# A change to a kernel

A Trainium2 kernel in raw Bass. Each change is traced through the code before it is run; then its result is given, and at the end why.

## The kernel

This version passes the check below. Parts that the changes do not touch are left out, as marked.

~~~python
from contextlib import ExitStack
import concourse.bass as bass
from concourse import mybir
F32 = mybir.dt.float32
F32R = mybir.dt.float32r
I32 = mybir.dt.int32
ALU = mybir.AluOpType
ACT = mybir.ActivationFunctionType
AX = mybir.AxisListType
P = 128
def gated_recurrent_moe_kernel(
    nc: bass.Bass,
# ... lines 13 to 31 left out
):
    BATCH, T, H = x.shape
    REC = w_in.shape[0]
    INTER = w_mlp_gate.shape[0]
    E, _, I = Wg.shape
    IS = Sg.shape[1]
    TOK = BATCH * T
    NT = TOK // P
    BT = 4
    BLK = BT * P
    NB = TOK // BLK
    RC = REC // P
    IC = INTER // P
    EC = -(-I // P)
    SC = -(-IS // P)
    IR = IS - P
# ... lines 48 to 63 stand in the diff
        def sem(name):
            return ctx.enter_context(nc.semaphore(name))
# ... lines 66 to 72 stand in the diff
        keep = sb("keep", [P, NB + 1])
        tiny = sb("tiny", [P, 3])
# ... lines 75 to 88 left out
        up_lo = sb("up_lo", [P, E, 2 * I], F32R)
        wd_sb = sb("wd_sb", [P, E, EC * P])
        mv = sb("mv", [P, NT, 2])
        std = sb("std", [P, NT])
        rstd = sb("rstd", [P, NT])
        msq = sb("msq", [P, NT])
        rms1 = sb("rms1", [P, NT])
        r1 = sb("r1", [P, NT])
# ... lines 97 to 113 left out
        slot_i = sb("slot_i", [P, 2, NT], I32)
        expert_f = sb("expert_f", [P, TILES])
        expert_i = sb("expert_i", [P, TILES], I32)
        h_tok = sb("h_tok", [P, BT, P])
# ... lines 118 to 135 left out
        s_tok = results[:, 0 : NT * P].rearrange("p (t d) -> p t d", d=P)
# ... lines 137 to 140 left out
        r2 = sb("r2", [P, BT])
        h2_tok = sb("h2_tok", [P, BT, P])
        squares = h2_tok
        h2_hi = sb("h2_hi", [P, BLK], F32R)
        h2_lo = sb("h2_lo", [P, BLK], F32R)
        xT = (results[:, 3 * BLK : 4 * BLK], results[:, 4 * BLK : 5 * BLK])
        xe_hi = part_hi[:, 0 : 2 * P].rearrange("p (k d) -> p k d", d=P)
        xe_lo = part_lo[:, 0 : 2 * P].rearrange("p (k d) -> p k d", d=P)
        actT = rec_room[:, 0 : 2 * EC * P].rearrange("p (k d) -> p k d", k=2)
# ... lines 150 to 156 stand in the diff
        ]
        def carve(base, at, shape):
# ... lines 159 to 161 left out
            flat = base[:, at[0] : at[0] + size]
            at[0] += size
            assert at[0] <= base.shape[1]
# ... lines 165 to 180 left out
        room = sb("room", [P, ROOM])
# ... lines 182 to 187 left out
        x_sb = carve(room, early, [P, NT, P])
        logit = carve(room, routing, [P, NT, E])
        first = carve(room, routing, [P, NT, E])
        second = carve(room, routing, [P, NT, E])
        scratch = carve(room, routing, [P, NT, E])
        chosen = carve(room, routing, [P, E, NT])
        ranked = carve(room, routing, [P, 2, E * NT])
        ranks = ranked[:, 0, :].rearrange("p (e t) -> p e t", t=NT)
        count = ranked[:, 1, :].rearrange("p (e t) -> p e t", t=NT)
        steps = carve(room, routing, [P, E, NT])
        offset = carve(room, routing, [P, E, NT])
# ... lines 199 to 205 stand in the diff
        small_loaded = sem("small_loaded")
        mlp_loaded = sem("mlp_loaded")
        shared_loaded = sem("shared_loaded")
        up_loaded = sem("up_loaded")
# ... lines 210 to 216 stand in the diff
        std_done = sem("std_done")
# ... lines 218 to 223 left out
        x_tok_done = sem("x_tok_done")
# ... lines 225 to 255 left out
        chosen_done = sem("chosen_done")
# ... lines 257 to 263 stand in the diff
        hT_lo_done = sem("hT_lo_done")
# ... lines 265 to 272 left out
        y_done = sem("y_done")
        proj_done = sem("proj_done")
        mid_done = sem("mid_done")
# ... lines 276 to 284 left out
        sh_out_done = sem("sh_out_done")
# ... lines 286 to 292 stand in the diff
        e_up_done = sem("e_up_done")
        e_silu_done = sem("e_silu_done")
        e_act_done = sem("e_act_done")
        e_actT_done = sem("e_actT_done")
# ... lines 297 to 303 stand in the diff
        silu_f_done = sem("silu_f_done")
# ... lines 305 to 311 left out
        def _(sp):
            def load_quarter(n):
                sp.dma_start(x_sb[:, n * QT : (n + 1) * QT, :], xt[:, n * QT : (n + 1) * QT, :]).then_inc(
# ... lines 315 to 318 left out
            sp.dma_start(raw_a[:, :, :], w_a.rearrange("(c p) h -> p c h", p=P)).then_inc(rec_loaded, 16)
            sp.dma_start(raw_rec[:, 0:RC, :], w_in.rearrange("(c p) h -> p c h", p=P)).then_inc(rec_loaded, 16)
            sp.dma_start(raw_rec[:, RC:, :], w_gate.rearrange("(c p) h -> p c h", p=P)).then_inc(rec_loaded, 16)
            sp.dma_start(ln1[:, :], ln1_w.rearrange("(p o) -> p o", o=1)).then_inc(small_loaded, 16)
            sp.dma_start(ln2[:, :], ln2_w.rearrange("(p o) -> p o", o=1)).then_inc(small_loaded, 16)
            for c in range(RC):
                sp.dma_start(ap_sb[:, c : c + 1], a_param[c * P : (c + 1) * P].rearrange("(p o) -> p o", o=1)).then_inc(
                    small_loaded, 16
                )
            sp.dma_start(raw_router[:, :], gate_w).then_inc(small_loaded, 16)
            load_quarter(2)
            load_quarter(3)
            sp.dma_start(raw_out[:, :], w_out).then_inc(out_loaded, 16)
            sp.dma_start(raw_down[:, :], w_mlp_down).then_inc(out_loaded, 16)
            sp.dma_start(raw_mlp[:, 0:IC, :], w_mlp_gate.rearrange("(c p) h -> p c h", p=P)).then_inc(mlp_loaded, 16)
            sp.dma_start(raw_mlp[:, IC:, :], w_mlp_up.rearrange("(c p) h -> p c h", p=P)).then_inc(mlp_loaded, 16)
            sp.wait_ge(pads_ready, 2)
            for src, at in ((Sg[:, 0:P], 0), (Su[:, 0:P], P), (Su[:, P:], 2 * P), (Sg[:, P:], 2 * P + GATES)):
                sp.dma_start(raw_shared[:, at : at + src.shape[1]], src).then_inc(shared_loaded, 16)
            sp.dma_start(sd_sb[:, 0, :], Sd[0:P, :]).then_inc(shared_loaded, 16)
            sp.dma_start(sd_sb[0:IR, 1, :], Sd[P:IS, :]).then_inc(shared_loaded, 16)
            sp.dma_start(raw_up[:, :, 0:I], Wg.rearrange("e h i -> h e i")).then_inc(up_loaded, 16)
            sp.dma_start(raw_up[:, :, I:], Wu.rearrange("e h i -> h e i")).then_inc(up_loaded, 16)
            for c in range(EC):
                n = min(P, I - c * P)
# ... lines 344 to 381 stand in the diff
                sp.wait_ge(gated_done, f + 1)
                store(f)
            for f in range(NB - 2, NB):
                sp.wait_ge(last_gated_done, f - (NB - 3))
                store(f)
# ... lines 387 to 393 stand in the diff
            pool.memset(rank_of[:, :, :], 0.0).then_inc(const_step, 1)
            pool.memset(raw_shared[:, 2 * P :], 0.0).then_inc(pads_ready, 1)
            pool.memset(wd_sb[:, :, (EC - 1) * P :], 0.0).then_inc(pads_ready, 1)
            pool.wait_ge(const_step, 4)
            pool.affine_select(
                out=ident[:, :], in_=ident[:, :], compare_op=ALU.not_equal, fill=1.0, base=0,
                pattern=[[-1, P]], channel_multiplier=1,
            ).then_inc(consts_ready, 1)
            pool.affine_select(
                out=below[:, :], in_=below[:, :], compare_op=ALU.is_gt, fill=0.0, base=0,
                pattern=[[1, P]], channel_multiplier=-1,
# ... lines 405 to 413 left out
            pool.memset(keep[:, 1 : NB : 2], 1.0).then_inc(consts_ready, 1)
# ... lines 415 to 419 left out
            def up_weight_lo(e):
                pool.wait_ge(up_hi_done, e + 1)
                pool.tensor_tensor(up_lo[:, e, :], raw_up[:, e, :], up_hi[:, e, :].bitcast(F32), ALU.subtract).then_inc(up_lo_done, 1)
            weight_lo(0)
            weight_lo(1)
            for e in range(4):
                up_weight_lo(e)
            pool.wait_ge(shared_split, 1)
            pool.tensor_tensor(sh_lo[:, :], raw_shared[:, :], sh_hi[:, :].bitcast(F32),
                               ALU.subtract).then_inc(shared_split, 1)
            weight_lo(2)
# ... lines 431 to 452 stand in the diff
                pool.wait_ge(s_done, f + 2)
                pool.tensor_tensor(got[0][:, rows, :], got[1][:, rows, :], s_tok[:, rows, :], ALU.mult).then_inc(
                    product_done, 1
                )
                pool.wait_ge(product_done, f + 1)
# ... lines 458 to 465 stand in the diff
        @block.tensor
        def _(pe):
# ... lines 468 to 480 left out
            turn_weights(turned, [raw_a[:, c, j * P : (j + 1) * P] for j in range(RC) for c in range(RC)]).then_inc(
# ... lines 482 to 488 left out
            router_banks = (bytok, pair[2][:, 0, :])
            logits_ps = pair[2][:, 1, 0 : NT * E].rearrange("p (t e) -> p t e", e=E)
            def turn_x(b):
                pe.wait_ge(xn_done, b + 1)
# ... lines 493 to 499 stand in the diff
                for k in range(BT):
                    last = pe.matmul(logits_ps[:, b * BT + k, :], xT[b % 2][:, k * P : (k + 1) * P],
                                     raw_router[:, :], start=True, stop=True)
                last.then_inc(logits_done, 1)
            def turn_h(b):
                pe.wait_ge(h_done, b + 1)
                for k in range(BT):
                    last = pe.transpose(turned[:, k * P : (k + 1) * P], h_tok[:, k, :], ident[:, :])
# ... lines 508 to 517 left out
            def project(b):
                pe.wait_ge(y_done, b + 1)
                if not (isinstance(b, int) and b == 0):
                    pe.wait_ge(shared_done, b)
                for c in range(RC):
                    for k in range(BT):
                        last = pe.matmul(bytok[:, k * P : (k + 1) * P], y[:, c, k * P : (k + 1) * P], wout_t[:, c, :],
                                         start=(c == 0 and k == 0), stop=(c == RC - 1), skip_group_check=True)
                last.then_inc(proj_done, 1)
            def turn_block_x(b):
                pe.wait_ge(x_tok_done, b + 1)
# ... lines 529 to 531 left out
            def shared_up(b, ahead):
                pe.wait_ge(xT_lo_done, b + 1)
                for c in range(SC):
                    pe.wait_ge((t_decay_done, x_in_done)[c], b + 1 + min(ahead, 1))
# ... lines 536 to 594 left out
            def run_block(b, ahead=2, before=1, projected=0):
                if not projected:
                    project(b)
                after = b if before else None
                if not before:
                    rank_tokens()
                    pe.wait_ge(wT_taken, 4)
                    pe.wait_ge(scaled_done, 2)
                if ahead:
                    pe.wait_ge(hT_lo_done, b + 2)
                    rec_pair(0, after)
                if not before:
                    pe.wait_ge(ranks_taken, 1)
                turn_block_x(b)
                if ahead:
                    rec_pair(1, after)
                    rec_pair(2, after)
                if not before:
                    pe.wait_ge(shared_split, 2)
                    pe.wait_ge(w_lo_done, 4)
                if before and not ahead:
                    mlp_down(b - 1)
                shared_up(b, ahead)
                if before and ahead:
                    mlp_down(b - 1, middle=lambda: turn_h2(b))
                else:
                    turn_h2(b)
                if not ahead:
                    shared_down(b)
                mlp_up(b, ahead, shared_end=ahead)
# ... lines 625 to 627 left out
            for b in range(NB):
# ... lines 629 to 631 left out
                if b == 0:
                    pe.wait_ge(w_lo_done, 2)
                    pe.wait_ge(hT_lo_done, 1)
# ... lines 635 to 647 left out
            pe.wait_ge(router_xT_taken, NB)
            rec_chunk(2, 0)
            pe.wait_ge(logits_taken, 1)
            rec_chunk(2, 1).then_inc(pair_done, 1)
# ... lines 652 to 670 stand in the diff
                    dst = pair[j % 2][:, g, 0:I]
                    hi = hi_flat[:, bass.ds(e * (2 * I) + g * I, I)]
                    lo = lo_flat[:, bass.ds(e * (2 * I) + g * I, I)]
                    pe.matmul(dst, xe_hi[:, j % 2, :], hi, start=True, stop=False)
                    pe.matmul(dst, xe_hi[:, j % 2, :], lo, start=False, stop=False)
# ... lines 676 to 695 stand in the diff
            e_turn(0, 0)
# ... lines 697 to 699 left out
            def e_step(i, j):
# ... lines 701 to 721 stand in the diff
            mlp_down(NB - 1, alone=True)
        @block.scalar
        def _(act):
            def root_of_variance(n):
                act.wait_ge(stats_done, n + 1)
                some = slice(n * QT, (n + 1) * QT)
                act.activation(std[:, some], mv[:, some, 1], ACT.Sqrt, bias=tiny[:, 0:1]).then_inc(std_done, 1)
            def root_of_mean_square(n):
                act.wait_ge(msq_done, n + 1)
                some = slice(n * QT, (n + 1) * QT)
                act.activation(rms1[:, some], msq[:, some], ACT.Sqrt, bias=tiny[:, 1:2]).then_inc(rms1_done, 1)
            def take(dst, src, scale=1.0):
                return act.activation(dst.rearrange("p a b -> p (a b)"), src, ACT.Copy, scale=scale)
            def take_x(b):
# ... lines 736 to 738 left out
                act.activation(xT[b % 2], (bytok[:, :], pair[2][:, 0, :])[b % 2], ACT.Copy).then_inc(router_xT_taken, 1)
            def h_hi(b):
                act.wait_ge(hT_done, b + 1)
                act.activation(hT_hi[:, :], turned[:, :], ACT.Copy).then_inc(hT_hi_done, 1)
# ... lines 743 to 750 left out
            take(wa_t[:, :, :], turned[:, :]).then_inc(waT_taken, 1)
# ... lines 752 to 818 left out
            def run_block(b, ahead=2, first=0):
                q = b * PAIRS + 3
                mid_squares(b)
                block_x_hi(b)
                if ahead:
                    rec_decay(b + 1, q)
                if ahead:
                    rec_x_in(q)
                if first:
                    experts_gap()
                mid_root(b)
                if ahead:
                    rec_root(b + 1)
                for n in range(SC):
                    take_silu(b, n, q + 3 * min(ahead, 1) + n)
                    if n == 0:
                        act.wait_ge(h2T_done, b + 1)
                        act.activation(h2_hi[:, :], turned[:, :], ACT.Copy).then_inc(h2_hi_done, 1)
                        if ahead:
                            rec_gate(q)
                if not ahead:
                    take_shared(b)
                    silu_final(NB - 3)
                    silu_final(NB - 2)
                for n in range(SC, SC + IC):
                    take_silu(b, n, q + 3 * min(ahead, 1) + n)
                    if n == SC + 1:
                        if ahead:
                            take_shared(b)
                        if ahead > 1:
                            h_hi(b + 2)
# ... lines 850 to 876 left out
            def experts_gap():
# ... lines 878 to 899 stand in the diff
            e_copy(0, 0)
            def e_step(i, j):
# ... lines 902 to 924 stand in the diff
            silu_final(NB - 1)
        @block.vector
        def _(dve):
            def flat(ap):
                return ap.rearrange("p a b -> p (a b)")
            def each(ap):
                return ap.unsqueeze(2).to_broadcast([P, NT, E])
# ... lines 932 to 934 left out
            def statistics(n):
                dve.wait_ge(x_loaded[n], 16)
                for t in range(n * QT, (n + 1) * QT):
                    dve.bn_stats(st6[:, t, :], x_sb[:, t, :]).then_inc(stats_step, 1)
# ... lines 939 to 942 left out
            def scales(n):
                some = slice(n * QT, (n + 1) * QT)
                dve.wait_ge(std_done, n + 1)
                dve.reciprocal(rstd[:, some], std[:, some]).then_inc(rstd_done, 1)
                dve.wait_ge(rstd_done, 2 * n + 1)
                dve.tensor_tensor(msq[:, some], mv[:, some, 1], rstd[:, some], ALU.mult).then_inc(rstd_done, 1)
                dve.wait_ge(rstd_done, 2 * n + 2)
                dve.tensor_tensor(msq[:, some], msq[:, some], rstd[:, some], ALU.mult).then_inc(msq_done, 1)
            def h_scales(n):
                some = slice(n * QT, (n + 1) * QT)
                dve.wait_ge(rms1_done, n + 1)
# ... lines 954 to 960 stand in the diff
                dve.wait_ge(xT_hi_done, b + 1)
                dve.tensor_tensor(part_lo[:, :], turned[:, :], part_hi[:, :].bitcast(F32), ALU.subtract).then_inc(
                    xT_lo_done, 1
                )
# ... lines 965 to 971 stand in the diff
                dve.tensor_tensor(hT_lo[:, :], turned[:, :], hT_hi[:, :].bitcast(F32), ALU.subtract).then_inc(
                    hT_lo_done, 1
                )
            def make_decay(b):
                dve.wait_ge(t_decay_done, b + 1)
                dve.tensor_scalar(decay[:, :, :], t_decay[:, :, :], 0.5, 0.5, ALU.mult, ALU.add).then_inc(decay_done, 1)
            def make_square(b):
                dve.wait_ge(decay_done, b + 1)
                dve.tensor_tensor(square[:, :, :], decay[:, :, :], decay[:, :, :], ALU.mult).then_inc(square_done, 1)
            def make_rest(b):
                dve.wait_ge(square_done, b + 1)
                dve.tensor_scalar(rest[:, :, :], square[:, :, :], -1.0, 1.0, ALU.mult, ALU.add).then_inc(rest_done, 1)
            def make_feed(b):
                dve.wait_ge(x_in_done, b + 1)
                dve.wait_ge(root_done, b + 1)
                dve.tensor_tensor(feed[:, :, :], root[:, :, :], x_in[:, :, :], ALU.mult).then_inc(feed_done, 1)
            def scan(b):
                dve.wait_ge(feed_done, b + 1)
                dve.wait_ge(carry_done, b + 1)
                for c in range(RC):
                    dve.tensor_tensor_scan(state[:, c, :], decay[:, c, :], feed[:, c, :], carry[:, c : c + 1],
                                           ALU.mult, ALU.add).then_inc(scan_done, 1)
            def make_y(b):
                dve.wait_ge(t_gate_done, b + 1)
                dve.wait_ge(scan_done, b * RC + RC)
                dve.tensor_scalar(carry[:, :], state[:, :, BLK - 1], keep[:, bass.ds(b + 1, 1)], None,
                                  ALU.mult).then_inc(carry_done, 1)
                dve.scalar_tensor_tensor(out=flat(y[:, :, :]), in0=flat(t_gate[:, :, :]), scalar=1.0,
                                         in1=flat(state[:, :, :]), op0=ALU.add, op1=ALU.mult).then_inc(y_done, 1)
            def tokens(ap, b):
# ... lines 1002 to 1008 stand in the diff
                dve.wait_ge(r2_done, b + 1)
                for k in range(BT):
                    last = dve.tensor_scalar(h2_tok[:, k, :], s_tok[:, b * BT + k, :], r2[:, k : k + 1], None, ALU.mult)
                last.then_inc(h2_done, 1)
            def make_h2_lo(b):
                dve.wait_ge(h2_hi_done, b + 1)
                dve.tensor_tensor(h2_lo[:, :], turned[:, :], h2_hi[:, :].bitcast(F32), ALU.subtract).then_inc(
                    h2_lo_done, 1
                )
            def shared_act(b, c):
                dve.wait_ge(silu_done, b * (SC + IC) + (c + 1))
                rows = (P, IR)[c]
                dve.tensor_tensor(sh_act[0:rows, c, :], silu_b[0:rows, c, :], pair[c][0:rows, 1 - c, :],
                                  ALU.mult).then_inc(sh_act_done, 1)
            def mlp_product(b, j):
                n = SC + j
                dve.wait_ge(silu_done, b * (SC + IC) + (n + 1))
                dve.tensor_tensor(mlp_act[:, j, :], silu_b[:, n % 2, :], pair[n % 3][:, 1, :], ALU.mult).then_inc(
                    mlp_act_done, 1
                )
            def make_s(b):
                dve.wait_ge(mlp_out_done, b + 1)
                dve.tensor_tensor(tokens(s_tok, b), bytok[:, :], tokens(s_tok, b), ALU.add).then_inc(s_done, 1)
# ... lines 1032 to 1051 left out
            def choose_second():
                best_of(logit[:, :, :], m2[:, :], second[:, :, :])
                dve.tensor_tensor(chosen[:, :, :].rearrange("p e t -> p t e"), first[:, :, :], second[:, :, :],
                                  ALU.add).then_inc(chosen_done, 1)
# ... lines 1056 to 1075 left out
            def find_slots():
                done(dve.tensor_tensor(slot[:, :, :], offset[:, :, :], ranks[:, :, :], ALU.add))
                for c, one_hot in enumerate((first, second)):
                    done(dve.tensor_tensor(scratch[:, :, :], one_hot[:, :, :],
                                           slot[:, :, :].rearrange("p e t -> p t e"), ALU.mult))
                    done(dve.tensor_reduce(slot_f[:, c, :], scratch[:, :, :], AX.X, ALU.add))
                dve.tensor_copy(slot_i[:, :, :], slot_f[:, :, :]).then_inc(slots_known, 1)
            def find_experts():
                done(dve.tensor_tensor(passed[:, :, :], tile_no[:, :, :],
                                       tiles_to[:, :].unsqueeze(1).to_broadcast([P, TILES, E]), ALU.is_ge))
                done(dve.tensor_reduce(expert_f[:, :], passed[:, :, :], AX.X, ALU.add))
                dve.tensor_scalar(expert_i[:, :], expert_f[:, :], float(E - 1), None, ALU.min).then_inc(
                    experts_known, 1
# ... lines 1089 to 1095 stand in the diff
                    dve.scalar_tensor_tensor(out=got[0][:, at, :], in0=got[0][:, at, :], scalar=p1[:, at],
                                             in1=shared[:, at, :], op0=ALU.mult, op1=ALU.add).then_inc(half_done, 1)
                for t in range(BT):
                    at = bass.ds(f * BT + t, 1)
                    dve.wait_ge(half_done, f * BT + (t + 1))
                    last = dve.scalar_tensor_tensor(out=got[1][:, at, :], in0=got[1][:, at, :], scalar=p2[:, at],
# ... lines 1102 to 1108 stand in the diff
                if steps:
                    steps[1]()
                for f in early_sums:
                    add_experts(f)
                x_lo(b)
                if ahead:
                    make_decay(b + 1)
                    make_square(b + 1)
                if ahead:
                    make_rest(b + 1)
                make_h2(b)
                if steps:
                    steps[2]()
                if ahead:
                    make_feed(b + 1)
                shared_act(b, 0)
                make_h2_lo(b)
                if state_free:
                    state_free()
                if ahead:
                    scan(b + 1)
                shared_act(b, 1)
                if before:
                    make_s(b - 1)
                if ahead > 1:
                    make_h(b + 2)
                for f in late_sums:
                    add_experts(f)
                if steps:
                    steps[3]()
                mlp_product(b, 0)
                if ahead:
                    make_y(b + 1)
                mlp_product(b, 1)
                if ahead > 1:
                    h_lo(b + 2)
                for j in range(2, IC):
                    mlp_product(b, j)
# ... lines 1147 to 1149 left out
            dve.engine_nop().then_inc(e_act_done, 1)
            dve.engine_nop().then_inc(e_copy_done, 2)
# ... lines 1152 to 1171 left out
            dve.tensor_scalar(ap_half[:, :], ap_sb[:, :], 0.5, None, ALU.mult).then_inc(ap_half_done, 1)
# ... lines 1173 to 1182 left out
            take_logits()
            choose_first()
# ... lines 1185 to 1206 stand in the diff
            e_act(0, 0)
            e_lo(0, 2)
            e_act(0, 1)
            def e_step(i, j):
# ... lines 1211 to 1224 stand in the diff
                    e_act(0, t + 1)
                e_out(0, t - 1)
            e_out(0, TILES - 1)
            def finish_last(f):
                rows = slice(f * BT, (f + 1) * BT)
                dve.wait_ge(silu_f_done, f + 1)
                dve.wait_ge(s_done, f + 2)
                dve.tensor_tensor(got[0][:, rows, :], got[1][:, rows, :], s_tok[:, rows, :], ALU.mult).then_inc(
                    last_product_done, 1
                )
                dve.wait_ge(last_product_done, f - (NB - 3))
                dve.wait_ge(x_again, 16)
                dve.tensor_tensor(got[0][:, rows, :], got[0][:, rows, :], x_back[:, rows, :], ALU.add).then_inc(
# ... lines 1238 to 1248 stand in the diff
            finish_last(NB - 1)
# ... lines 1250 to 1255 left out
_OUTS = [((4, 1024, 128), "float32")]
def kernel(**inputs):
# ... lines 1258 to 1272 left out
    got = tuple(r.results[0][f"out_{i}_dram"] for i in range(len(_OUTS)))
    return got[0]
~~~

## The check

Each version is built for the chip and then run in the instruction-level simulator with its race detector on. The run must end, and the outputs must be finite and agree with the reference within bounds. A version can fail by a data race, a semaphore race, a deadlock, NaN or inf, wrong values, a read of memory that it has not written, or a refusal by the build. The simulator fills memory that was never written with NaN and refuses most reads of bytes that still belong to an earlier tile.

## Change 1, to the kernel above

~~~diff
--- before.py
+++ after.py
@@ -48,16 +48,19 @@
     GATES = P // 2
     TILES = 2 * TOK // P + E - 1
     SLOTS = TILES * P
+    LOOPED = (TILES - 2) // 8 * 8
     QT = NT // 4
-    HALF = NB // 2
+    FRONT = 5
+    RING = 8
+    W = P + 2
+    ROW = P + 1
     BIG = 3.0e38
-    ZW = 2 * EC * P
     ROOM = 2 * NT * E + TILES * E + NT * (P + 6)
     assert NB == 8 and H == P and T % BLK == 0 and T // BLK == 2 and IC == 4 and RC == 2 and SC == 2 and IR <= GATES
     xt = x.rearrange("b (t p) d -> p (b t) d", p=P)
     ot = out.rearrange("b (t p) d -> p (b t) d", p=P)
-    slots = nc.dram_tensor("slots", (SLOTS, P), F32, kind="Internal").ap()
-    moved = nc.dram_tensor("moved", (SLOTS, P), F32, kind="Internal").ap()
+    slots = nc.dram_tensor("slots", (SLOTS, ROW), F32, kind="Internal").ap()
+    moved = nc.dram_tensor("moved", (2 * TOK + P, P), F32, kind="Internal").ap()
     with ExitStack() as ctx:
         def sb(name, shape, dt=F32):
             return ctx.enter_context(nc.sbuf_tensor(name, shape, dt))
@@ -66,7 +69,9 @@
         pair = [ctx.enter_context(nc.psum_tensor(f"pair{i}", [P, 2, 512], F32)) for i in range(3)]
         turned = ctx.enter_context(nc.psum_tensor("turned", [P, 512], F32))
         bytok = ctx.enter_context(nc.psum_tensor("bytok", [P, 512], F32))
-        xn = sb("xn", [P, NT, P])
+        xn = sb("xn", [P, NT, W])
+        home = xn[:, :, P].bitcast(I32)
+        blank = sb("blank", [P, ROW])
         ident = sb("ident", [P, P])
         below = sb("below", [P, P])
         ones = sb("ones", [P, P])
@@ -150,7 +155,6 @@
         silu_e = rec_room[:, 2 * RC * BLK : 2 * RC * BLK + 2 * I].rearrange("p (k d) -> p k d", k=2)
         y_tile = state[:, :, :].rearrange("p a b -> p (a b)")[:, 0 : 4 * P].rearrange("p (k d) -> p k d", d=P)
         act_e = sb("act_e", [P, 2, EC * P])
-        zeros = act_e[:, :, :].rearrange("p a b -> p (a b)")
         got = [
             room_e[:, :, :].rearrange("p e i -> p (e i)")[:, 0 : NT * P].bitcast(F32).rearrange("p (t d) -> p t d", d=P)
             for room_e in (up_hi, up_lo)
@@ -199,7 +203,7 @@
         slot = carve(room, routing, [P, E, NT])
         passed = carve(room, routing, [P, TILES, E])
         x_back = room[:, 0 : NT * P].rearrange("p (t d) -> p t d", d=P)
-        x_tile = room[:, NT * P : NT * P + 4 * P].rearrange("p (k d) -> p k d", d=P)
+        x_tile = room[:, NT * P : NT * P + RING * W].rearrange("p (k d) -> p k d", d=W)
         x_loaded = [sem(f"x_loaded{n}") for n in range(4)]
         rec_loaded = sem("rec_loaded")
         out_loaded = sem("out_loaded")
@@ -210,7 +214,8 @@
         down_loaded = sem("down_loaded")
         zeroed = sem("zeroed")
         pads_ready = sem("pads_ready")
-        zeros_ready = sem("zeros_ready")
+        blank_step = sem("blank_step")
+        blank_ready = sem("blank_ready")
         consts_ready = sem("consts_ready")
         const_step = sem("const_step")
         stats_done = sem("stats_done")
@@ -257,7 +262,8 @@
         ranks_done = sem("ranks_done")
         slots_known = sem("slots_known")
         experts_known = sem("experts_known")
-        scattered = sem("scattered")
+        scattered = [[sem(f"scattered{c}{h}") for h in range(2)] for c in range(2)]
+        home_moved = sem("home_moved")
         h_done = sem("h_done")
         hT_done = sem("hT_done")
         hT_hi_done = sem("hT_hi_done")
@@ -286,7 +292,7 @@
         shared_done = sem("shared_done")
         mlp_out_done = sem("mlp_out_done")
         s_done = sem("s_done")
-        tile_loaded = [sem(f"tile_loaded{i}") for i in range(4)]
+        tile_loaded = [sem(f"tile_loaded{i}") for i in range(RING)]
         eT_done = sem("eT_done")
         e_hi_done = sem("e_hi_done")
         e_lo_done = sem("e_lo_done")
@@ -297,7 +303,7 @@
         e_copy_done = sem("e_copy_done")
         e_down_done = sem("e_down_done")
         e_out_done = sem("e_out_done")
-        tile_stored = [sem(f"tile_stored{i}") for i in range(4)]
+        tile_back = [sem(f"tile_back{i}") for i in range(RING)]
         gathered = [sem(f"gathered{f}") for f in range(NB)]
         x_again = sem("x_again")
         summed = sem("summed")
@@ -344,38 +350,29 @@
                 sp.dma_start(
                     wd_sb[0:n, :, c * P : (c + 1) * P], Wd[:, c * P : c * P + n, :].rearrange("e i h -> i e h")
                 ).then_inc(down_loaded, 16)
-            sp.wait_ge(zeros_ready, 1)
-            flat = slots.rearrange("(p n) d -> p (n d)", p=P)
-            for c in range(0, SLOTS, ZW):
-                n = min(ZW, SLOTS - c)
-                sp.dma_start(flat[:, c : c + n], zeros[:, 0:n]).then_inc(zeroed, 16)
+            sp.wait_ge(blank_ready, 1)
+            sp.dma_start(slots.rearrange("(n p) d -> p n d", p=P),
+                         blank[:, :].unsqueeze(1).to_broadcast([P, TILES, ROW])).then_inc(zeroed, 16)
             sp.wait_ge(experts_known, 1)
             sp.dma_start(x_back[:, :, :], xt).then_inc(x_again, 16)
-            def load_tile(i, j):
-                sp.dma_start(x_tile[:, j % 4, :], slots[bass.ds((i * 4 + j) * P, P), :]).then_inc(
-                    tile_loaded[j % 4], 16
-                )
-            def store_tile(i, j):
-                sp.wait_ge(e_out_done, i * 4 + (j + 4))
-                sp.dma_start(moved[bass.ds((i * 4 + j) * P, P), :], y_tile[:, j % 4, :]).then_inc(
-                    tile_stored[j % 4], 16
-                )
-            sp.wait_ge(scattered, 16 * 2 * NT)
-            for j in range(4):
-                load_tile(0, j)
-            for j in range(4):
-                sp.wait_ge(eT_done, j + 1)
-                load_tile(1, j)
-            with sp.Fori(2, TILES // 4) as i:
-                for j in range(4):
-                    sp.wait_ge(eT_done, i * 4 + (j - 3))
-                    load_tile(i, j)
-                    store_tile(i - 2, j)
-            for t in range(TILES - TILES % 4, TILES):
-                sp.wait_ge(eT_done, t - 3)
-                load_tile(0, t)
-            for t in range(TILES - TILES % 4 - 8, TILES):
-                store_tile(0, t)
+            def load_tile(t):
+                sp.dma_start(x_tile[:, t % RING, 0:ROW], slots[t * P : (t + 1) * P, :]).then_inc(tile_loaded[t % RING], 16)
+            for c in range(2):
+                for h in range(2):
+                    sp.wait_ge(scattered[c][h], 16 * NT // 2)
+            for t in range(RING):
+                load_tile(t)
+            for t in range(RING, TILES):
+                sp.wait_ge(tile_back[t % RING], 16 * (t // RING))
+                load_tile(t)
+            for k in range(RING):
+                sp.wait_ge(tile_back[k], 16 * -(-(TILES - k) // RING))
+            for f in range(NB):
+                for c in range(2):
+                    sp.dma_start(
+                        got[c][:, f * BT : (f + 1) * BT, :],
+                        moved[c * TOK + f * BLK : c * TOK + (f + 1) * BLK, :].rearrange("(t p) d -> p t d", p=P),
+                    ).then_inc(gathered[f], 16)
             def store(f):
                 sp.dma_start(ot[:, bass.ds(f * BT, BT), :], got[0][:, bass.ds(f * BT, BT), :]).then_inc(out_stored, 16)
             with sp.Fori(0, NB - 2) as f:
@@ -387,7 +384,12 @@
             sp.wait_ge(out_stored, 16 * NB)
         @block.gpsimd
         def _(pool):
-            pool.memset(zeros[:, :], 0.0).then_inc(zeros_ready, 1)
+            pool.memset(act_e[:, :, :], 0.0).then_inc(blank_step, 1)
+            pool.memset(blank[:, :], 0.0).then_inc(blank_step, 1)
+            pool.wait_ge(blank_step, 2)
+            pool.iota(blank[:, P : P + 1].bitcast(I32), pattern=[[0, 1]], base=2 * TOK,
+                      channel_multiplier=1).then_inc(blank_ready, 1)
+            pool.iota(home, pattern=[[P, NT]], base=0, channel_multiplier=1).then_inc(home_moved, 1)
             pool.memset(ident[:, :], 0.0).then_inc(const_step, 1)
             pool.memset(ones[:, :], 1.0).then_inc(const_step, 1)
             pool.memset(below[:, :], 1.0).then_inc(const_step, 1)
@@ -431,22 +433,29 @@
             weight_lo(3)
             for e in range(4, E):
                 up_weight_lo(e)
-            pool.wait_ge(zeroed, 16 * -(-SLOTS // ZW))
+            def scatter(c, t):
+                pool.indirect_dma_start(
+                    slots, bass.IndirectOffsetOnAxis(ap=slot_i[:, c, t : t + 1], axis=0), xn[:, t, 0:ROW], None
+                ).then_inc(scattered[c][t // (NT // 2)], 16)
+            pool.wait_ge(zeroed, 16)
             pool.wait_ge(slots_known, 1)
             pool.wait_ge(xn_done, NB)
+            pool.wait_ge(home_moved, 1)
             for t in range(NT):
-                for c in range(2):
-                    pool.indirect_dma_start(
-                        slots, bass.IndirectOffsetOnAxis(ap=slot_i[:, c, t : t + 1], axis=0), xn[:, t, :], None
-                    ).then_inc(scattered, 16)
-            for k in range(4):
-                pool.wait_ge(tile_stored[k], 16 * -(-(TILES - k) // 4))
-            def gather(f):
-                for t in range(f * BT, (f + 1) * BT):
-                    for c in range(2):
-                        pool.indirect_dma_start(
-                            got[c][:, t, :], None, moved, bass.IndirectOffsetOnAxis(ap=slot_i[:, c, t : t + 1], axis=0)
-                        ).then_inc(gathered[f], 16)
+                scatter(0, t)
+            for h in range(2):
+                some = slice(h * NT // 2, (h + 1) * NT // 2)
+                pool.wait_ge(scattered[0][h], 16 * NT // 2)
+                pool.tensor_scalar(home[:, some], home[:, some], TOK, None, ALU.add).then_inc(home_moved, 1)
+                pool.wait_ge(home_moved, 2 + h)
+                for t in range(h * NT // 2, (h + 1) * NT // 2):
+                    scatter(1, t)
+            for t in range(TILES):
+                pool.wait_ge(e_out_done, t + 4)
+                pool.indirect_dma_start(
+                    moved, bass.IndirectOffsetOnAxis(ap=x_tile[:, t % RING, P : P + 1].bitcast(I32), axis=0),
+                    y_tile[:, t % 4, :], None
+                ).then_inc(tile_back[t % RING], 16)
             def finish(f):
                 rows = slice(f * BT, (f + 1) * BT)
                 pool.wait_ge(silu_f_done, f + 1)
@@ -458,8 +467,6 @@
                 pool.tensor_tensor(got[0][:, rows, :], got[0][:, rows, :], x_back[:, rows, :], ALU.add).then_inc(
                     gated_done, 1
                 )
-            for f in range(NB):
-                gather(f)
             pool.wait_ge(x_again, 16)
             for f in range(NB - 2):
                 finish(f)
@@ -493,7 +500,7 @@
                 if b >= 2:
                     pe.wait_ge(router_xT_taken, b - 1)
                 for k in range(BT):
-                    last = pe.transpose(router_banks[b % 2][:, k * P : (k + 1) * P], xn[:, b * BT + k, :], ident[:, :])
+                    last = pe.transpose(router_banks[b % 2][:, k * P : (k + 1) * P], xn[:, b * BT + k, 0:P], ident[:, :])
                 last.then_inc(router_xT_done, 1)
             def logits(b):
                 pe.wait_ge(router_xT_taken, b + 1)
@@ -652,19 +659,19 @@
             turn_h(1)
             pe.wait_ge(wT_taken, 3)
             run_block(0, before=0)
-            with pe.Fori(1, HALF) as b:
+            with pe.Fori(1, FRONT) as b:
                 run_block(b)
             def e_turn(i, j):
-                pe.wait_ge(tile_loaded[j % 4], i * 16 + (j // 4 + 1) * 16)
-                pe.transpose(turned[:, 0:P], x_tile[:, j % 4, :], ident[:, :]).then_inc(eT_done, 1)
+                pe.wait_ge(tile_loaded[j % RING], i * 16 + (j // RING + 1) * 16)
+                pe.transpose(turned[:, 0:P], x_tile[:, j % RING, 0:P], ident[:, :]).then_inc(eT_done, 1)
             expert_regs = [pe.alloc_register(f"expert{k}") for k in range(4)]
             hi_flat = up_hi[:, :, :].rearrange("p e i -> p (e i)")
             lo_flat = up_lo[:, :, :].rearrange("p e i -> p (e i)")
             wd_flat = wd_sb[:, :, :].rearrange("p e i -> p (e i)")
             def e_up(i, j, turn_next=True):
-                pe.reg_load(expert_regs[j % 4], expert_i[0:1, bass.ds(i * 4 + j, 1)])
+                pe.reg_load(expert_regs[j % 4], expert_i[0:1, bass.ds(i * RING + j, 1)])
                 e = pe.snap(expert_regs[j % 4], min_val=0, max_val=E - 1)
-                pe.wait_ge(e_lo_done, i * 4 + (j + 1))
+                pe.wait_ge(e_lo_done, i * RING + (j + 1))
                 if turn_next:
                     e_turn(i, j + 1)
                 for g in range(2):
@@ -676,20 +683,20 @@
                     last = pe.matmul(dst, xe_lo[:, j % 2, :], hi, start=False, stop=True)
                 last.then_inc(e_up_done, 1)
             def e_turn_act(i, j):
-                pe.wait_ge(e_act_done, i * 4 + (j + 2))
+                pe.wait_ge(e_act_done, i * RING + (j + 2))
                 for c in range(EC):
                     last = pe.transpose(pair[2][:, 0, c * P : (c + 1) * P], act_e[:, j % 2, c * P : (c + 1) * P],
                                         ident[:, :])
                 last.then_inc(e_actT_done, 1)
             def e_down(i, j):
                 e = pe.snap(expert_regs[j % 4], min_val=0, max_val=E - 1)
-                pe.wait_ge(e_copy_done, i * 4 + (j + 3))
-                pe.wait_ge(e_out_done, i * 4 + (j + 3))
+                pe.wait_ge(e_copy_done, i * RING + (j + 3))
+                pe.wait_ge(e_out_done, i * RING + (j + 3))
                 for c in range(EC):
                     last = pe.matmul(pair[2][:, 1, 0:P], actT[:, j % 2, c * P : (c + 1) * P],
                                      wd_flat[:, bass.ds(e * (EC * P) + c * P, P)], start=(c == 0), stop=(c == EC - 1))
                 last.then_inc(e_down_done, 1)
-            pe.wait_ge(hT_lo_done, HALF + 2)
+            pe.wait_ge(hT_lo_done, FRONT + 2)
             pe.wait_ge(experts_known, 1)
             pe.wait_ge(up_lo_done, E)
             pe.wait_ge(down_loaded, 16 * EC)
@@ -701,21 +708,21 @@
                 e_up(i, j + 1)
                 e_down(i, j - 1)
                 e_turn_act(i, j)
-            for j in range(1, 4):
+            for j in range(1, RING):
                 e_step(0, j)
-            with pe.Fori(1, (TILES - 3) // 4) as i:
-                for j in range(4):
+            with pe.Fori(1, LOOPED // RING) as i:
+                for j in range(RING):
                     e_step(i, j)
-            for t in range(TILES - 3, TILES):
+            for t in range(LOOPED, TILES):
                 if t + 1 < TILES:
                     e_up(0, t + 1, turn_next=t + 2 < TILES)
                 e_down(0, t - 1)
                 e_turn_act(0, t)
-            project(HALF)
+            project(FRONT)
             e_down(0, TILES - 1)
             pe.wait_ge(e_out_done, TILES + 3)
-            run_block(HALF, projected=1)
-            for b in range(HALF + 1, NB - 2):
+            run_block(FRONT, projected=1)
+            for b in range(FRONT + 1, NB - 2):
                 run_block(b)
             run_block(NB - 2, ahead=1)
             run_block(NB - 1, ahead=0)
@@ -878,22 +885,22 @@
                 act.wait_ge(gap_done, 1)
                 act.activation(egap[:, :], gap[:, :], ACT.Exp).then_inc(egap_done, 1)
             run_block(0, first=1)
-            with act.Fori(1, HALF) as b:
+            with act.Fori(1, FRONT) as b:
                 run_block(b)
             def e_hi(i, j):
-                act.wait_ge(eT_done, i * 4 + (j + 1))
+                act.wait_ge(eT_done, i * RING + (j + 1))
                 act.activation(xe_hi[:, j % 2, :], turned[:, 0:P], ACT.Copy).then_inc(e_hi_done, 1)
             def e_silu(i, j):
-                act.wait_ge(e_up_done, i * 4 + (j + 1))
-                if not (isinstance(i, int) and i * 4 + j < 2):
-                    act.wait_ge(e_act_done, i * 4 + j)
+                act.wait_ge(e_up_done, i * RING + (j + 1))
+                if not (isinstance(i, int) and i * RING + j < 2):
+                    act.wait_ge(e_act_done, i * RING + j)
                 act.activation(silu_e[:, j % 2, :], pair[j % 2][:, 0, 0:I], ACT.Silu).then_inc(e_silu_done, 1)
             def e_copy(i, j):
-                act.wait_ge(e_actT_done, i * 4 + (j + 1))
+                act.wait_ge(e_actT_done, i * RING + (j + 1))
                 act.activation(actT[:, j % 2, :], pair[2][:, 0, 0 : EC * P], ACT.Copy).then_inc(e_copy_done, 1)
             e_hi(0, 0)
             e_hi(0, 1)
-            act.wait_ge(y_done, HALF + 1)
+            act.wait_ge(y_done, FRONT + 1)
             e_silu(0, 0)
             e_hi(0, 2)
             e_silu(0, 1)
@@ -902,23 +909,22 @@
                 e_hi(i, j + 2)
                 e_silu(i, j + 1)
                 e_copy(i, j)
-            for j in range(1, 4):
+            for j in range(1, RING):
                 e_step(0, j)
-            with act.Fori(1, (TILES - 3) // 4) as i:
-                for j in range(4):
+            with act.Fori(1, LOOPED // RING) as i:
+                for j in range(RING):
                     e_step(i, j)
-            for t in range(TILES - 3, TILES):
+            for t in range(LOOPED, TILES):
                 if t + 2 < TILES:
                     e_hi(0, t + 2)
                 if t + 1 < TILES:
                     e_silu(0, t + 1)
                 e_copy(0, t)
-            run_block(HALF)
+            run_block(FRONT)
             silu_final(0)
-            run_block(HALF + 1)
             silu_final(1)
+            run_block(NB - 2, ahead=1)
             silu_final(2)
-            run_block(NB - 2, ahead=1)
             silu_final(3)
             silu_final(4)
             run_block(NB - 1, ahead=0)
@@ -954,7 +960,7 @@
                 dve.reciprocal(r1[:, some], rms1[:, some]).then_inc(r1_done, 1)
             def normalise(b):
                 for t in range(b * BT, (b + 1) * BT):
-                    last = dve.tensor_scalar(xn[:, t, :], x_sb[:, t, :], mv[:, t, 0:1], rstd[:, t : t + 1],
+                    last = dve.tensor_scalar(xn[:, t, 0:P], x_sb[:, t, :], mv[:, t, 0:1], rstd[:, t : t + 1],
                                              ALU.subtract, ALU.mult)
                 last.then_inc(xn_done, 1)
             def x_lo(b):
@@ -965,7 +971,7 @@
             def make_h(b):
                 for k in range(BT):
                     t = b * BT + k
-                    last = dve.tensor_scalar(h_tok[:, k, :], xn[:, t, :], r1[:, bass.ds(t, 1)], None, ALU.mult)
+                    last = dve.tensor_scalar(h_tok[:, k, :], xn[:, t, 0:P], r1[:, bass.ds(t, 1)], None, ALU.mult)
                 last.then_inc(h_done, 1)
             def h_lo(b):
                 dve.wait_ge(hT_hi_done, b + 1)
@@ -1002,7 +1008,8 @@
                 return ap[:, bass.ds(b * BT, BT), :].rearrange("p t d -> p (t d)")
             def middle(b):
                 dve.wait_ge(proj_done, b + 1)
-                dve.tensor_tensor(tokens(s_tok, b), bytok[:, :], tokens(xn, b), ALU.add).then_inc(mid_done, 1)
+                dve.tensor_tensor(s_tok[:, bass.ds(b * BT, BT), :], bytok[:, :].rearrange("p (t d) -> p t d", d=P),
+                                  xn[:, bass.ds(b * BT, BT), 0:P], ALU.add).then_inc(mid_done, 1)
             def make_h2(b):
                 dve.wait_ge(rms2_done, b + 1)
                 dve.reciprocal(r2[:, :], rms2[:, :]).then_inc(r2_done, 1)
@@ -1089,7 +1096,7 @@
                 )
                 shares()
             def add_experts(f):
-                dve.wait_ge(gathered[f], 16 * 2 * BT)
+                dve.wait_ge(gathered[f], 16 * 2)
                 dve.wait_ge(shared_done, f + 1)
                 for t in range(BT):
                     at = bass.ds(f * BT + t, 1)
@@ -1102,7 +1109,7 @@
                                                     in1=got[0][:, at, :], op0=ALU.mult, op1=ALU.add)
                 last.then_inc(summed, 1)
             def run_block(b, ahead=2, before=1, steps=None, early_sums=(), late_sums=(), state_free=None):
-                dve.tensor_copy(h_tok[:, :, :], xn[:, bass.ds(b * BT, BT), :]).then_inc(x_tok_done, 1)
+                dve.tensor_copy(h_tok[:, :, :], xn[:, bass.ds(b * BT, BT), 0:P]).then_inc(x_tok_done, 1)
                 if steps:
                     steps[0]()
                 middle(b)
@@ -1185,22 +1192,22 @@
             make_y(0)
             h_lo(1)
             run_block(0, before=0, steps=[choose_second, place, find_slots, find_experts])
-            with dve.Fori(1, HALF) as b:
+            with dve.Fori(1, FRONT) as b:
                 run_block(b)
             def e_lo(i, j):
-                dve.wait_ge(e_hi_done, i * 4 + (j + 1))
+                dve.wait_ge(e_hi_done, i * RING + (j + 1))
                 dve.tensor_tensor(xe_lo[:, j % 2, :], turned[:, 0:P], xe_hi[:, j % 2, :].bitcast(F32),
                                   ALU.subtract).then_inc(e_lo_done, 1)
             def e_act(i, j):
-                dve.wait_ge(e_silu_done, i * 4 + (j + 1))
-                if not (isinstance(i, int) and i * 4 + j < 2):
-                    dve.wait_ge(e_actT_done, i * 4 + (j - 1))
+                dve.wait_ge(e_silu_done, i * RING + (j + 1))
+                if not (isinstance(i, int) and i * RING + j < 2):
+                    dve.wait_ge(e_actT_done, i * RING + (j - 1))
                 dve.tensor_tensor(act_e[:, j % 2, 0:I], silu_e[:, j % 2, :], pair[j % 2][:, 1, 0:I],
                                   ALU.mult).then_inc(e_act_done, 1)
             def e_out(i, j):
-                dve.wait_ge(e_down_done, i * 4 + (j + 1))
-                if not (isinstance(i, int) and i * 4 + j < 4):
-                    dve.wait_ge(tile_stored[j % 4], i * 16 + (j // 4) * 16)
+                dve.wait_ge(e_down_done, i * RING + (j + 1))
+                if not (isinstance(i, int) and i * RING + j < 4):
+                    dve.wait_ge(tile_back[(j - 4) % RING], i * 16 + ((j - 4) // RING + 1) * 16)
                 dve.tensor_copy(y_tile[:, j % 4, :], pair[2][:, 1, 0:P]).then_inc(e_out_done, 1)
             e_lo(0, 0)
             e_lo(0, 1)
@@ -1211,14 +1218,12 @@
                 e_lo(i, j + 2)
                 e_act(i, j + 1)
                 e_out(i, j - 1)
-            for j in range(1, 4):
+            for j in range(1, RING):
                 e_step(0, j)
-            for j in range(4):
-                e_step(1, j)
-            with dve.Fori(2, (TILES - 3) // 4) as i:
-                for j in range(4):
+            with dve.Fori(1, LOOPED // RING) as i:
+                for j in range(RING):
                     e_step(i, j)
-            for t in range(TILES - 3, TILES):
+            for t in range(LOOPED, TILES):
                 if t + 2 < TILES:
                     e_lo(0, t + 2)
                 if t + 1 < TILES:
@@ -1238,11 +1243,10 @@
                     last_gated_done, 1
                 )
             def tiles_stored():
-                for k in range(4):
-                    dve.wait_ge(tile_stored[k], 16 * -(-(TILES - k) // 4))
-            run_block(HALF, late_sums=[0], state_free=tiles_stored)
-            run_block(HALF + 1, early_sums=[1], late_sums=[2])
-            run_block(NB - 2, ahead=1, early_sums=[3], late_sums=[4])
+                for k in range(RING):
+                    dve.wait_ge(tile_back[k], 16 * -(-(TILES - k) // RING))
+            run_block(FRONT, late_sums=[0, 1], state_free=tiles_stored)
+            run_block(NB - 2, ahead=1, early_sums=[2], late_sums=[3, 4])
             run_block(NB - 1, ahead=0, early_sums=[5], late_sums=[6, 7])
             finish_last(NB - 2)
             make_s(NB - 1)
~~~

### Trace

1. Hunks in order.
- Constants: LOOPED, FRONT=5 (was HALF=4), RING=8, W=130, ROW=129. `slots` rows become 129 floats and `moved` becomes 2*TOK+P = 8320 rows.
- `xn` is [P, NT, 130], with `home` as its column 128 in int32. `blank` is new and `zeros` goes.
- `x_tile` has 8 slots of 130 words.
- Semaphores: `blank_step`, `blank_ready`, `scattered[c][h]`, `home_moved`, eight `tile_loaded` and eight `tile_back`.
- SP: one blank fill, ring loads, two plain gathers per block. Pool: iotas, two scatter passes, an indirect write of `moved`.
- PE, ACT and DVE: slices 0:P, RING indices, FRONT blocks before the experts, and regrouped sums.

2. Sizes. TOK=4096, NT=32, NB=8. E is not printed. The old loop bound (TILES-3)//4 with a tail from TILES-3 needs TILES-3 divisible by 4, so E=8 and TILES=71 fits. Then LOOPED = 69//8*8 = 64, and ROOM = 512+568+4288 = 5368 words. `x_tile` ends at 4096+1040 = 5136, inside it. SBUF grows by 256+516 bytes per partition.

3. Could the wider `x_tile` hit live routing data? The carve bases are left out. SP passes `experts_known` and all four `scattered` waits before the first load. The printed room users `slot` and `passed` are read by DVE ops leading up to `slots_known` and `experts_known`. No printed line reads that room later.

4. Blank fill. Pool memsets `act_e` and `blank`, waits `blank_step` 2, then writes column 128 with 8192+p and raises `blank_ready`. SP waits for it and writes every row n*128+p. Columns 0..128 are all written. `act_e` still gets its zero padding. Pool waits `zeroed` 16 before scattering, which is one DMA.

5. Token addresses. iota gives home[p,t] = 128t+p, the token number under "(t p)". The iota is finished at `home_moved` 1. DVE writes only `xn[:, t, 0:P]`, disjoint from it, and Pool waits `xn_done` NB. Column 129 is never read.

6. Could `home` change under a scatter that still reads it? Half h has 16 first-choice scatters, so `scattered[0][h]` reaches 256. The wait is 16*32//2 = 256, the full count. The add then raises `home_moved` to 2+h, and `pool.wait_ge(home_moved, 2 + h)` stands before scatter(1,t). The second half's column is disjoint from the first's. 4096+4095 = 8191 is exact in fp32, so even converted arithmetic is right. The immediate and the strided int32 output raise no stated hardware rule.

7. Load ring. Load t waits `tile_back[t%8]` at 16*(t//8). t=8 waits 16, from tile 0. t=70 waits slot 6 at 128, its eighth arrival, tile 62. That write-back follows e_out, which follows e_down, e_up and the transpose, so both the PE read and the index read are over.

8. Pool's index read has no `tile_loaded` wait of its own. `e_out_done` at t+4 stands for tile t, given the initial 3 implied by `pe.wait_ge(e_out_done, TILES + 3)`. That increment follows `e_down_done`, itself behind `e_turn`, which waited for `tile_loaded`. The load is ordered by that chain.

9. `y_tile` reuse. For t=8i+j, e_out waits for tile t-4.
- j=4: semaphore 0 at 16i+16, tile 8i, arrival i+1.
- i=1, j=0, tile 8: semaphore 4 at 16, tile 4.
- The loop call with j=-1: -5 modulo 8 is 3, count 16i, tile 8i-5, arrival i.
- Tail t=70: tile 66, semaphore 2, (66//8+1)*16 = 144, its ninth arrival.
All four match.

10. Loop boundaries. Steps 1..7 are unrolled, the loop covers i=1..7 (tiles 8..63), the tail 64..70. At j=7, `e_up(i, 8)` turns tile 8i+9: slot 1, wait 16i+32, its second arrival after 16i. At step 63 the turn reaches tile 65, below 71. In the tail, step 69 runs e_up(70) without a turn and step 70 runs none. Register j%4 still holds t-1 at e_down, since e_up rewrote (t+1)%4. Parity of `pair` and `xe` holds as 8 is even. The DVE and ACT loops have equal bounds.

11. Do the indirect writes of `moved` overlap? Real rows c*TOK+token are each named once. Within one tile pad rows 8192+p differ by partition, so no index repeats in one DMA. Across DMAs they do repeat: every padded tile names some of the same 128 rows. Blank tiles can stand next to each other at the end, and step 9 orders DMA t only after t-4. So tiles 69 and 70 can both write row 8192+p with no wait between them. The Trainium skill's page "DMA: Bandwidth & Descriptors" says a shared queue does not order two DMAs. The effect: the reads stop at `moved[... c * TOK + (f + 1) * BLK]`, at most row 8191, so no value depends on it. Whether a detector resolves data-dependent rows is not visible here. The passing scatters to `slots` were mutually unordered too, but their rows were distinct, so they exclude only a detector that charges the whole tensor. This stays an open risk.

12. Gathers. SP waits each `tile_back[k]` at ceil((71-k)/8): 9 arrivals for k≤6, 8 for k=7. Those totals are 63+8 = 71. `got` overlays `up_hi` and `up_lo`, whose last matmul reads precede these. Two DMAs per block give 32, and `add_experts` waits 32. Rows "(t p)" match home. Pool's `finish` lost its direct gather order but waits `silu_f_done`, behind `summed` and `gathered`.

13. FRONT=5. Blocks 1..4 loop and make h up to 6, so `hT_lo_done` reaches 7 = FRONT+2. Block 4 makes y(5), so `y_done` is 6 = FRONT+1. Afterwards come 5, then 6 with ahead=1, then 7. The PE range(6,6) is empty, matching ACT and DVE. `scan(6)` overwrites `state`, which holds `y_tile`, after `state_free` waits for all tiles.

14. Can the regrouped sums lock? DVE block 5 adds sums 0,1 before mlp_product, and ACT takes silu_final 0,1 after its block 5. Block 6 adds 2, 3, 4 and ACT finishes them afterwards. In block 7 silu_final 5,6 need sums 5 and 6, which precede mlp_product. Sum 7 needs `shared_done` 8, from take_shared placed before those silus. Pool and SP need nothing later from ACT for the gathers. No cycle.

15. `middle` keeps its element order with 3-D views; PSUM is the only PSUM input. Plain DMAs keep the int bits, and small ints read as finite denormals. About 13 more semaphores are unlikely to be too many.

16. Forecast: the counts, buffer reuse and addresses close, so a pass is likelier. The riskiest new access is the indirect write of `moved`: real rows are unique and ordered against reads by `sp.wait_ge(tile_back[k], ...)`. The repeated pad rows of step 11 are the one possible failure, a data race, if the detector follows actual rows.

Verdict before the run: it passes the check (chance of passing: 70 in 100).

### Result

The version failed with a data race.

~~~text
RaceCondition: Single-core race (core 0)
WRITE(moved) without proper synchronization with prior op WRITE(moved) that updates tile_back2 to 144, but this WRITE only waited on tile_back2 >= 128. Both are SDMA packets (numbered per (queue, engine) ring, over the whole run, in the order their producers registered them): prior is packet #130 on SWDGE queue 0 (qPoolDynamic) engine 14; current is packet #131 on SWDGE queue 0 (qPoolDynamic) engine 14: same ring (engine 14), but no packet from #130 up to (not including) #131 carries DMB or WB, and a bit on the later packet itself orders nothing before it. Remedy: DMB or WB on the earlier pack [cut]
Prior Instruction I-794 :  PL DMACopy out=[dt.float32@moved_set:[[128, 8320], [1, 128]]] in=[dt.float32@state_set+256:[[1024, 128], [1, 128]], dt.int32@room_set+4484:[[5368, 128], [1, 1]], R[Pool_last_index_792]] queue=qPoolDynamic mode=Copy oob_is_err=True cce_op=AluOpType.bypass single_packet=False ant_dge_precooked=False  update:S[tile_back2]+=16
Current Instruction I-798 :  PL DMACopy out=[dt.float32@moved_set:[[128, 8320], [1, 128]]] in=[dt.float32@state_set+384:[[1024, 128], [1, 128]], dt.int32@room_set+4614:[[5368, 128], [1, 1]], R[Pool_last_index_796]] queue=qPoolDynamic mode=Copy oob_is_err=True cce_op=AluOpType.bypass single_packet=False ant_dge_precooked=False  update:S[tile_back3]+=16
~~~

## Why change 1 failed

Another version passed the same check. Against the failing version (the hunks that bear on the fault; 2 others are left out):

~~~diff
--- before.py
+++ after.py
@@ -60,7 +60,7 @@
     xt = x.rearrange("b (t p) d -> p (b t) d", p=P)
     ot = out.rearrange("b (t p) d -> p (b t) d", p=P)
     slots = nc.dram_tensor("slots", (SLOTS, ROW), F32, kind="Internal").ap()
-    moved = nc.dram_tensor("moved", (2 * TOK + P, P), F32, kind="Internal").ap()
+    moved = nc.dram_tensor("moved", (2 * TOK + RING * P, P), F32, kind="Internal").ap()
     with ExitStack() as ctx:
         def sb(name, shape, dt=F32):
             return ctx.enter_context(nc.sbuf_tensor(name, shape, dt))
@@ -155,6 +154,7 @@
         silu_e = rec_room[:, 2 * RC * BLK : 2 * RC * BLK + 2 * I].rearrange("p (k d) -> p k d", k=2)
         y_tile = state[:, :, :].rearrange("p a b -> p (a b)")[:, 0 : 4 * P].rearrange("p (k d) -> p k d", d=P)
         act_e = sb("act_e", [P, 2, EC * P])
+        blank = up_lo[:, :, :].rearrange("p e i -> p (e i)")[:, 0 : RING * ROW].bitcast(F32).rearrange("p (k d) -> p k d", d=ROW)
         got = [
             room_e[:, :, :].rearrange("p e i -> p (e i)")[:, 0 : NT * P].bitcast(F32).rearrange("p (t d) -> p t d", d=P)
             for room_e in (up_hi, up_lo)
@@ -351,8 +351,10 @@
                     wd_sb[0:n, :, c * P : (c + 1) * P], Wd[:, c * P : c * P + n, :].rearrange("e i h -> i e h")
                 ).then_inc(down_loaded, 16)
             sp.wait_ge(blank_ready, 1)
-            sp.dma_start(slots.rearrange("(n p) d -> p n d", p=P),
-                         blank[:, :].unsqueeze(1).to_broadcast([P, TILES, ROW])).then_inc(zeroed, 16)
+            for t in range(0, TILES, RING):
+                n = min(RING, TILES - t)
+                sp.dma_start(slots[t * P : (t + n) * P, :].rearrange("(k p) d -> p k d", p=P),
+                             blank[:, 0:n, :]).then_inc(zeroed, 16)
             sp.wait_ge(experts_known, 1)
             sp.dma_start(x_back[:, :, :], xt).then_inc(x_again, 16)
             def load_tile(t):
@@ -385,9 +387,9 @@
         @block.gpsimd
         def _(pool):
             pool.memset(act_e[:, :, :], 0.0).then_inc(blank_step, 1)
-            pool.memset(blank[:, :], 0.0).then_inc(blank_step, 1)
+            pool.memset(blank[:, :, :], 0.0).then_inc(blank_step, 1)
             pool.wait_ge(blank_step, 2)
-            pool.iota(blank[:, P : P + 1].bitcast(I32), pattern=[[0, 1]], base=2 * TOK,
+            pool.iota(blank[:, :, P].bitcast(I32), pattern=[[P, RING]], base=2 * TOK,
                       channel_multiplier=1).then_inc(blank_ready, 1)
             pool.iota(home, pattern=[[P, NT]], base=0, channel_multiplier=1).then_inc(home_moved, 1)
             pool.memset(ident[:, :], 0.0).then_inc(const_step, 1)
@@ -424,6 +426,7 @@
                 pool.tensor_tensor(up_lo[:, e, :], raw_up[:, e, :], up_hi[:, e, :].bitcast(F32), ALU.subtract).then_inc(up_lo_done, 1)
             weight_lo(0)
             weight_lo(1)
+            pool.wait_ge(zeroed, 16 * -(-TILES // RING))
             for e in range(4):
                 up_weight_lo(e)
             pool.wait_ge(shared_split, 1)
~~~

Every blank row of `slots` carries an address from `base=2 * TOK, channel_multiplier=1`: 8192+p, the same in every tile. Each padded tile therefore writes its unused rows to the same 128 rows of `moved`.

The two instructions read their addresses at `room_set+4484` and `+4614`, which are 4096+2·130+128 and 4096+3·130+128. Those are ring slots 2 and 3. `tile_back2` reaching 144 is slot 2's ninth arrival, tile 66, so the current write is tile 67. Packet #130 fits: 64 scatters, then tile 66. Tile 67 inherits only `tile_back2 >= 128`, tile 58's arrival. Its own chain, `e_out_done` and `tile_back[(j - 4) % RING]`, reaches tile 63, not 66. The message supplies the rule: two writes of the same bytes on one ring are unordered without a barrier bit or a wait. The Trainium skill's DMA page agrees.

The repair gives `moved` RING*P spare rows. `pattern=[[P, RING]]` numbers eight blank tiles separately, and the fill in groups of RING puts block t%8 into tile t. Tiles t and t+8 still share rows, but load t+8 waits for `tile_back[t % RING]`. That orders the writes, a cure. `blank` now sits in `up_lo`, so the wait on `zeroed` stands before `up_weight_lo`.

Only the checker objects: the gathers end at row 8191, so no output reads the contested rows. On a chip: not run.

The trace in hindsight. Step 11 reached the fault. It saw that "tiles 69 and 70 can both write row 8192+p with no wait between them", cited the right rule, then left it as "an open risk" because the detector's view of data-dependent rows was unknown. Step 16 turned that into a likely pass. That unread rows cannot change a value says nothing about a race check, which concerns two unordered writes to the same memory.

The overlap could have been counted. With 71 tiles and 8192 real rows, 71·128−8192 = 896 rows are always pads, sharing 128 addresses. Reuse is ordered only four tiles back. Two or more wholly blank tiles stand together at the end, and neighbours among them must collide; the assignment needs unusually full padding in the used tiles to avoid having two. So the overlap was near certain, and only the checker's resolution of rows was open. A detector charging the whole tensor was already excluded, as step 11 says, by the unordered scatters to `slots` in the version that passed.

The example pair was 69 and 70; the message names 66 and 67, by the same mechanism. The other counts hold, and the row length 5368 confirms E=8.

To carry over. When padded rows of an indirect write are sent to spare rows, list which DMAs name the same spare row and check that a completion wait orders each such pair, even if nothing reads those rows. The spare area must span as many DMAs as can be in flight before that wait.
